# A change to a kernel

A Trainium2 kernel in raw Bass. Each change is traced through the code before it is run; then its result is given, and at the end why.

## The inputs

The reference program's inputs, by name, type and shape:

~~~text
L0_attn_x: float32 [2, 1024, 128]
L0_attn_Wg_w: float32 [128, 128]
L0_attn_Wg_b: float32 [128]
L0_attn_Wr_w: float32 [128, 128]
L0_attn_Wr_b: float32 [128]
L0_attn_Wk_w: float32 [128, 128]
L0_attn_Wk_b: float32 [128]
L0_attn_Wv_w: float32 [128, 128]
L0_attn_Wv_b: float32 [128]
L0_attn_Wo_w: float32 [128, 128]
L0_attn_Wo_b: float32 [128]
L0_attn_mg: float32 [128]
L0_attn_mr: float32 [128]
L0_attn_mk: float32 [128]
L0_attn_mv: float32 [128]
L0_attn_w: float32 [16, 8]
L0_attn_u: float32 [16, 8]
L0_ffn_Wqkv: float32 [6, 128, 3072]
L0_ffn_q_scale: float32 [6, 64]
L0_ffn_k_scale: float32 [6, 64]
L0_ffn_Wo: float32 [6, 1024, 128]
L0_ffn_ln_g: float32 [6, 128]
L0_ffn_ln_b: float32 [6, 128]
L0_ffn_W1: float32 [6, 128, 682]
L0_ffn_b1: float32 [6, 682]
L0_ffn_W2: float32 [6, 341, 128]
L0_ffn_b2: float32 [6, 128]
L0_c: float32 [2, 128]
L0_wmod: float32 [128, 768]
L1_attn_w_qkv: float32 [3072, 128]
L1_attn_w_out: float32 [128, 1024]
L1_attn_rel_bias: float32 [255, 16]
L1_ffn_gate_w: float32 [128, 8]
L1_ffn_w1: float32 [8, 128, 512]
L1_ffn_b1: float32 [8, 512]
L1_ffn_w2: float32 [8, 512, 128]
L1_ffn_b2: float32 [8, 128]
L1_c: float32 [2, 128]
L1_wmod: float32 [128, 768]
~~~

## The kernel

This version passes the check below. Parts that the changes do not touch are left out, as marked.

~~~python
from contextlib import ExitStack
import concourse.bass as bass
import concourse.mybir as mybir
F32 = mybir.dt.float32
BF16 = mybir.dt.bfloat16
F32R = mybir.dt.float32r
U32 = mybir.dt.uint32
ALU = mybir.AluOpType
ACT = mybir.ActivationFunctionType
AX = mybir.AxisListType
P = 128
B = 2
N = 1024
TOK = B * N
CH = 512
NCH = TOK // CH
PAD = 33
LAYERS = 6
HEADS = 16
HD = 64
PAIRS = HEADS // 2
WIN = 32
BLK = 128
WPB = BLK // WIN
SLOTS = TOK // BLK
INNER = HEADS * HD
FF = 341
FB = 3
FROWS = [128, 128, FF - 256]
EXPERTS = 8
EF = 512
EFB = EF // P
TB = TOK // P
LN_EPS = 1e-5
def build(nc, A, out):
    with ExitStack() as whole:
        def sb(name, shape, dt=F32, ctx=whole):
            return ctx.enter_context(nc.sbuf_tensor(name, shape, dt))
        def sem(name, ctx=whole):
            return ctx.enter_context(nc.semaphore(name))
        bank = whole.enter_context(nc.psum_tensor("bank", [P, 8, CH], F32))
# ... lines 42 to 44 left out
        ident = sb("ident", [P, P])
        mean_w = sb("mean_w", [P, P])
        eps = sb("eps", [P, 1])
        mod = sb("mod", [P, 2, 6, B])
        gate_a = sb("gate_a", [P, 2, 2, B])
        def x_chunk(c):
            return x_main[:, c // 2, (c % 2) * CH:(c % 2 + 1) * CH]
        def padded(t, c):
            return t[:, c // 2, PAD + (c % 2) * CH:PAD + (c % 2 + 1) * CH]
# ... lines 54 to 56 left out
def time_mixing_and_local(nc, A, sb, sem, bank, ident, mean_w, eps, x_main, h_in, h_mid, mod, gate_a):
    ALL = LAYERS * SLOTS
    PAIR = 2 * BLK
    CHUNKS = ALL // 2
    BLOCKS = SLOTS // 2
    WCH = 6
    WS = 10
    with ExitStack() as ctx:
        def buf(name, shape, dt=F32):
            return sb(f"lt_{name}", shape, dt, ctx=ctx)
        w_high = buf("w_high", [P, WS, CH], F32R)
        w_low = buf("w_low", [P, WS, CH], F32R)
# ... lines 69 to 78 left out
        center_w = buf("center_w", [P, P])
# ... lines 80 to 103 left out
        SV = (0, 1, 2)
        TURN = (3, 4, 5, 6)
        STAT = 7
# ... lines 107 to 113 left out
        S = type("S", (), sems)
# ... lines 115 to 120 left out
        STEPS = range(-4, ALL + 6)
        PARTS = 5
# ... lines 123 to 127 left out
        def batches(u):
            return (u,) if u < B else range(B)
        def last_flat(t, u):
            return t[:, 0:CH if u < B + 1 else PAIR]
# ... lines 132 to 142 left out
        T = type("T", (), t_sems)
# ... lines 144 to 155 left out
        stat = rows(prob[:, :, :, :, :].rearrange("p a h b k -> p (a h b k)"), NCH)
        mixed = v[:, :, :, :, :].rearrange("p r w h d -> p (r w h d)").rearrange("p (r i n) -> p r i n", r=2, i=4)
        diff, key = (rows(q_t[:, i, :, :].rearrange("p h t -> p (h t)"), 2) for i in range(2))
        acc = rows(prob_t[:, :, :, :].rearrange("p r h t -> p (r h t)"), NCH)
# ... lines 160 to 164 left out
        KEY, VALUE = (0, 0, 0, 0), (1, 1, 1, 1)
        RECEIVE, GATE = (2, 2, 0, 0), (3, 3, 1, 1)
        GROUP_MEAN, GROUP_VAR = (4, 4, 2, 2), (5, 5, 7, 7)
        OUTPUT, SECOND_VAR = (6, 6, 0, 0), (3, 3, 1, 1)
# ... lines 169 to 389 left out
                def split_low(k):
                    pool.wait_ge(S.w_high, k + 1)
                    pool.tensor_tensor(w_low[:, k % WS, :], w_raw[:, k % 2, :], w_high[:, k % WS, :].bitcast(F32),
                                       ALU.subtract).then_inc(S.w_low, 1)
# ... lines 394 to 587 left out
                def center(c):
                    pe.wait_ge(S.f_x, 32 * (c + 1))
                    if c >= 1:
                        pe.wait_ge(S.f_scaled, c)
                    pe.matmul(bank[:, STAT, 0:PAIR], center_w[:, :], f_x[:, :, :].rearrange("p b t -> p (b t)"),
                              start=True, stop=True).then_inc(S.f_mean, 1)
                def variance(c):
                    pe.wait_ge(S.f_squared, c + 1)
                    pe.matmul(bank[:, STAT, PAIR:2 * PAIR], mean_w[:, :], f_squares[:, :], start=True, stop=True)\
                      .then_inc(S.f_var, 1)
                def up(c, j):
                    r, m = c // BLOCKS % 2, FROWS[j]
                    if j == 0:
                        pe.wait_ge(S.f_normed, c + 1)
                    wait_free(pe, "up", c, j)
                    o = bank[0:m, turn_bank("up", c, j), :]
                    pe.matmul(o[:, 0:PAIR], w_1[:, r, FF + j * P:FF + j * P + m], f_norm[:, :], start=True, stop=True)
                    pe.matmul(o[:, PAIR:2 * PAIR], w_1[:, r, j * P:j * P + m], f_norm[:, :], start=True, stop=True)\
                      .then_inc(S.up, 1)
                def down(c):
                    pe.wait_ge(S.hidden, FB * (c + 1))
                    wait_free(pe, "down", c, 0)
                    for j in range(FB):
                        m = FROWS[j]
                        mm = pe.matmul(bank[:, turn_bank("down", c, 0), 0:PAIR], w_2[0:m, c // BLOCKS % 2, j, :],
                                       f_hid[0:m, j, :], start=j == 0, stop=j == FB - 1)
                    mm.then_inc(S.down, 1)
# ... lines 615 to 821 left out
                def split_high(k):
                    act.wait_ge(s_w[k % 2], 16 * (k // 2 + 1))
                    wait_place(act, k)
                    act.copy(w_high[:, k % WS, :], w_raw[:, k % 2, :]).then_inc(S.w_high, 1)
# ... lines 826 to 852 left out
                def empty_turned(g, j):
                    if g >= 2 and j == 0:
                        act.wait_ge(S.scores, g - 1)
                    act.wait_ge(S.turned, 4 * g + j + 1)
                    src = bank[:, turn_bank("turn", g, j), :].rearrange("p (h t) -> p h t", t=BLK)
                    if j < 2:
                        dst = q_t[:, g % 2, 4 * j:4 * j + 4, :]
                    else:
                        if j == 2 and has_look(g):
                            act.wait_ge(s_klook[g % 2], 16 * ((BLOCKS - 1) * (g // SLOTS) + g % SLOTS // 2))
                        elif j == 2 and g >= SLOTS:
                            act.wait_ge(S.k_cleared, 2 * (g // SLOTS - 1) + g % 2 + 1)
                        dst = k_t[:, g % 2, 4 * j - 8:4 * j - 4, WIN:WIN + BLK]
                    act.copy(dst, src).then_inc(S.turn_out, 1)
# ... lines 867 to 880 left out
                def square(c):
                    act.wait_ge(S.f_mean, c + 1)
                    act.activation(f_squares[:, :], bank[:, STAT, 0:PAIR], ACT.Square).then_inc(S.f_squared, 1)
                def inverse_dev(c):
                    act.wait_ge(S.f_var, c + 1)
                    act.activation(f_rstd[:, :], bank[:, STAT, PAIR:2 * PAIR], ACT.Ln, bias=eps[:, :]).then_inc(S.f_ln, 1)
                    act.wait_ge(S.f_ln, c + 1)
                    act.activation(f_rstd[:, :], f_rstd[:, :], ACT.Exp, scale=-0.5).then_inc(S.f_rstd, 1)
# ... lines 889 to 1159 left out
                    dve.scalar_tensor_tensor(out=f_hid[0:m, j, :], in0=bank[0:m, turn_bank("up", c, j), PAIR:2 * PAIR],
                                             scalar=lvec[0:m, c // BLOCKS % 2, 3 + j:4 + j], in1=f_gate[0:m, j, :],
                                             op0=ALU.add, op1=ALU.mult).then_inc(S.hidden, 1)
                def finish(c):
                    dve.wait_ge(S.down, c + 1)
                    if c % BLOCKS < BLOCKS - 1:
                        dve.wait_ge(s_x[(c + 1) % 2], 32 * ((c + 1) // 2 + 1))
                    dve.scalar_tensor_tensor(out=block(h_in, c),
                                             in0=bank[:, turn_bank("down", c, 0), 0:PAIR].rearrange("p (b t) -> p b t", b=B),
                                             scalar=lvec[:, c // BLOCKS % 2, 2:3], in1=block(h_mid, c),
                                             op0=ALU.add, op1=ALU.add).then_inc(S.ff_out, 1)
# ... lines 1171 to 1375 left out
def full_attention(nc, A, sb, sem, bank, ident, h_in, padded, x_chunk, mod):
    QB = N // P
    PER = B * QB
    UNITS = PAIRS * PER
    HALVES = PAIRS * B
    UPQ = 4
    QUADS = UNITS // UPQ
    QPH = QB // UPQ
    KB = N // 32
    JW = 256
    JPH = 12
    SCALE = HD ** -0.5
    with ExitStack() as ctx:
        def buf(name, shape, dt=F32):
            return sb(f"fa_{name}", shape, dt, ctx=ctx)
# ... lines 1391 to 1417 left out
        S = type("S", (), sems)
# ... lines 1419 to 1421 left out
        JOBS = ((1, 0), (1, 1), (1, 2), (1, 3), (0, 0), (0, 1), (2, 0), (2, 1), (2, 2), (2, 3), (0, 2), (0, 3))
        LOWS = [j for j in range(JPH) if JOBS[j][0] < 2]
        VALUES = [j for j in range(JPH) if JOBS[j][0] == 2]
# ... lines 1425 to 1472 left out
        STEPS = range(UNITS + 2 * UPQ)
        with nc.Block(no_gpsimd_drain=True) as block:
            @block.sync
            def _(sp):
                def load_w(p):
                    if p >= 2:
                        sp.wait_ge(S.proj, JPH * 2 * (p - 1))
                    sp.dma_start(w[:, p % 2, :, :], A["fa_w"][p]).then_inc(s_w[p % 2], 16)
                def load_w_out(p):
                    if p >= 2:
                        sp.wait_ge(S.out, 2 * UPQ * (p - 1))
                    sp.dma_start(w_out[:, p % 2, :], A["fa_wout"][p]).then_inc(s_wo[p % 2], 16)
                def load_rel(p):
                    if p >= 1:
                        sp.wait_ge(S.rel_low, p)
                    sp.dma_start(rel[:, :, :], A["fa_rel"][p]).then_inc(S.rel_in, 16)
                def place_v(half):
                    sp.wait_ge(S.v_tok, len(VALUES) * (half + 1))
                    if half >= 2:
                        sp.wait_ge(S.av, UPQ * QPH * (half - 1))
                    blocks = v[:, half % 2, :, :].rearrange("p (t i) d -> p t i d", i=UPQ)
                    for i in range(4):
                        for a in range(4):
                            exponents = 3 * (QB * half - 1) + 4 * i + a
                            if exponents > 0:
                                sp.wait_ge(S.probs, exponents)
                            sp.dma_start(blocks[32 * a:32 * a + 32, :, i, :], v_tok[32 * i:32 * i + 32, :, :])\
                              .then_inc(S.v, 16)
                load_w(0)
                sp.dma_start(anti_in[:, :], A["anti"]).then_inc(S.load, 16)
                load_rel(0)
                load_w_out(0)
                load_w(1)
                load_w_out(1)
                place_v(0)
                for half in range(1, HALVES):
                    if half % 2 == 1 and half // 2 + 2 < PAIRS:
                        load_w(half // 2 + 2)
                    place_v(half)
                    if half % 2 == 1 and half // 2 + 1 < PAIRS:
                        load_rel(half // 2 + 1)
                    if half % 2 == 0 and 2 <= half // 2 + 1 < PAIRS:
                        load_w_out(half // 2 + 1)
                sp.wait_ge(S.load, 16)
                for r in range(2):
                    sp.wait_ge(s_w[r], 16 * PAIRS // 2)
                    sp.wait_ge(s_wo[r], 16 * PAIRS // 2)
                sp.wait_ge(S.rel_in, 16 * PAIRS)
                sp.wait_ge(S.v, 256 * HALVES)
            @block.gpsimd
            def _(pool):
                def make_low(j):
                    half, i = j // JPH, j % JPH
                    kind, part = JOBS[i]
                    cols = slice(JW * part, JW * part + JW)
                    n = lows_done(half, LOWS.index(i))
                    pool.wait_ge(S.high, n + 1)
                    pool.tensor_tensor(qk_low[:, kind, half % 2, cols], raw[:, n % 4, :],
                                       qk_high[:, kind, half % 2, cols].bitcast(F32), ALU.subtract).then_inc(S.low, 1)
                def split_rel(p):
                    pool.wait_ge(S.rel_high, p + 1)
                    pool.tensor_tensor(rel_low[:, :, :], rel[:, :, :], rel_high[:, :, :].bitcast(F32), ALU.subtract)\
                        .then_inc(S.rel_low, 1)
                def widen(q):
                    pool.wait_ge(S.inv, q + 1)
                    if q >= 1:
                        pool.wait_ge(S.wide_t, q)
                    pool.tensor_copy(inv_wide[:, :, :, :], inv_sum[:, :, :].unsqueeze(3).to_broadcast([P, 2, UPQ, 32]))\
                        .then_inc(S.wide, 1)
                def divide(q):
                    pool.wait_ge(S.att, q + 1)
                    if q >= 2:
                        pool.wait_ge(S.out, 2 * (q - 1))
                    pool.tensor_tensor(att_t[:, q % 2, :].rearrange("p (u a r) -> p a u r", u=UPQ, a=4),
                                       att[:, :, :].rearrange("p a (u r) -> p a u r", u=UPQ),
                                       inv_all[:, :, :].rearrange("p a (u r) -> p a u r", u=UPQ),
                                       ALU.mult).then_inc(S.att_t, 1)
                def add(n):
                    pool.wait_ge(S.y, n + 1)
                    c = n // 2 % NCH
                    if n >= 2 * NCH:
                        pool.wait_ge(S.x, n - 2 * NCH + 1)
                    x = x_chunk(c)[:, n % 2 * JW:n % 2 * JW + JW]
                    pool.tensor_tensor(x, x, y[:, n % 2, :], ALU.add).then_inc(S.x, 1)
                pool.memset(mean_32[:, :], 1.0 / 32).then_inc(S.mean, 1)
                for i in LOWS:
                    make_low(i)
                for u in STEPS:
                    if u % UPQ == 1:
                        if weighed_at(u) is not None:
                            widen(weighed_at(u))
                        for n in outs_at(u):
                            add(n)
                    if u % UPQ == 3 and weighed_at(u) is not None:
                        divide(weighed_at(u))
                    for j in jobs_at(u):
                        if j % JPH in LOWS:
                            make_low(j)
                    if u % PER == 3 and u // PER < PAIRS:
                        split_rel(u // PER)
                pool.wait_ge(S.x, 2 * QUADS)
# ... lines 1574 to 1770 left out
            def _(dve):
                def ready_rel(p):
                    dve.wait_ge(S.rel_in, 16 * (p + 1))
                    for par in range(2):
                        dve.tensor_scalar(rel[:, par, 0:2 * P - 1], rel[:, par, 0:2 * P - 1], rel[:, par, 2 * P - 1:2 * P],
                                          None, ALU.subtract).then_inc(S.rel, 1)
                    dve.wait_ge(S.rel, 4 * p + 2)
                    for par in range(2):
                        dve.memset(rel[:, par, 2 * P - 1:2 * P], 0.0).then_inc(S.rel, 1)
                def maximum(u):
                    dve.wait_ge(S.scores, u + 1)
                    for par in range(2):
                        if u >= 2:
                            dve.wait_ge(S.probs, 3 * (u - 2) + 1 + 2 * par)
                        dve.tensor_reduce(neg_max[:, u % 2, par:par + 1],
                                          bank[:, 2 * par:2 * par + 2, :].rearrange("p a n -> p (a n)"),
                                          AX.X, ALU.max, negate=True).then_inc(S.negmax, 1)
                def turn(u):
                    q = u // UPQ
                    if u % UPQ == 0 and q >= 2:
                        dve.wait_ge(S.av, UPQ * (q - 1))
                    for par in range(2):
                        dve.wait_ge(S.probs, 3 * u + 1 + 2 * par)
                        dve.transpose(prob_t[:, q % 2, par, u % UPQ, :], prob[:, u % 2, par, :]).then_inc(S.turned, 1)
                def invert(q):
                    r = row_sum[:, q % 2, :, :]
                    dve.wait_ge(S.probs, 3 * UPQ * (q + 1))
                    dve.tensor_tensor(r[:, :, 1:2], r[:, :, 1:2], r[:, :, 2:3], ALU.add).then_inc(S.sums, 1)
                    dve.wait_ge(S.sums, q + 1)
                    if q >= 1:
                        dve.wait_ge(S.wide, q)
                    dve.reciprocal(inv_sum[:, :, :].rearrange("p a u -> p u a"), r[:, :, 0:2]).then_inc(S.inv, 1)
                def turn_inverse(q):
                    dve.wait_ge(S.wide, q + 1)
                    if q >= 1:
                        dve.wait_ge(S.inv_all, q)
                    dve.transpose(inv_t[:, :, :, :].rearrange("p a u r -> p (a u r)"),
                                  inv_wide[:, :, :, :].rearrange("p a u r -> p (a u r)")).then_inc(S.wide_t, 1)
                ready_rel(0)
                maximum(0)
                for u in STEPS:
                    s, q = u % UPQ, weighed_at(u)
                    if u + 1 < UNITS:
                        maximum(u + 1)
                    if u < UNITS:
                        turn(u)
                    if q is not None:
                        if s == 0:
                            invert(q)
                        elif s == 1:
                            turn_inverse(q)
                    if u % PER == 2 and 1 <= u // PER < PAIRS:
                        ready_rel(u // PER)
        nc.all_engine_barrier(sems_to_clear=range(min(numbers), max(numbers) + 1))
def experts(nc, A, sb, sem, bank, ident, mean_w, eps, h_in, x_main, mod, out):
    CHUNKS = EXPERTS * NCH
    with ExitStack() as ctx:
        def buf(name, shape, dt=F32):
            return sb(f"ex_{name}", shape, dt, ctx=ctx)
        center_w = buf("center_w", [P, P])
        stat = buf("stat", [P, NCH, CH])
        gate_w = buf("gate_w", [P, EXPERTS])
        b2_rows = buf("b2_rows", [EXPERTS, P])
        b2 = buf("b2", [P, EXPERTS])
        iota = buf("iota", [P, EXPERTS])
        logits = buf("logits", [P, TB, EXPERTS])
# ... lines 1837 to 1839 left out
        pick = buf("pick", [P, 2, TB, EXPERTS])
        wt = buf("wt", [P, 4, TB])
        cw = buf("cw", [P, TB, EXPERTS])
        cw_t = buf("cw_t", [EXPERTS, TOK])
        cw_all = buf("cw_all", [P, 2, NCH, CH])
        cw_kept = nc.dram_tensor("cw_kept", (EXPERTS, TOK), F32, kind="Internal").ap()
        w1 = buf("w1", [P, 2, EF])
        w1_high = buf("w1_high", [P, 2, EF], F32R)
        w1_low = buf("w1_low", [P, 2, EF], F32R)
        w2 = buf("w2", [P, 2, EFB, P])
        w2_high = buf("w2_high", [P, 2, EFB, P], F32R)
        w2_low = buf("w2_low", [P, 2, EFB, P], F32R)
# ... lines 1852 to 1856 left out
        hid_low = buf("hid_low", [P, 2, EFB, CH], F32R)
        part = buf("part", [P, CH])
        acc = buf("acc", [P, NCH, CH])
        y = buf("y", [P, NCH, 4, P])
        names = ("center mean squared var ln rstd scaled h gate b2 b2_turned b2_out iota w1_even w1_odd w2_even w2_odd b1_even b1_odd h_high h_low w_high w_low logits logits_out top index "
                 "index_f diff exp wt pick cw cw_turned cw_t cw_kept cw_even cw_odd up gelu high_even high_odd hid_low down part added done turned "
                 "y out").split()
        S = type("S", (), {n: sem(f"s_ex_{n}") for n in names})
        s_w1 = (S.w1_even, S.w1_odd)
        s_w2 = (S.w2_even, S.w2_odd)
        s_b1 = (S.b1_even, S.b1_odd)
        s_cw = (S.cw_even, S.cw_odd)
        UP, DOWN = (0, 1, 2, 3), (4, 5)
        def h_chunk(c):
            return h_in[:, c // 2, PAD + (c % 2) * CH:PAD + (c % 2) * CH + CH]
        def x_chunk(c):
            return x_main[:, c // 2, (c % 2) * CH:(c % 2) * CH + CH]
        with nc.Block(no_gpsimd_drain=True) as block:
            @block.sync
            def _(sp):
                def load_expert(e):
                    r = e % 2
                    if e >= 2:
                        sp.wait_ge(S.w_low, 2 * (e - 1))
                        sp.wait_ge(S.gelu, EFB * NCH * (e - 1))
                    sp.dma_start(w1[:, r, :], A["ex_w1"][e]).then_inc(s_w1[r], 16)
                    sp.dma_start(b1[:, r, :], A["ex_b1"][e]).then_inc(s_b1[r], 16)
                    sp.dma_start(w2[:, r, :, :], A["ex_w2"][e]).then_inc(s_w2[r], 16)
                def spread_weights(e):
                    if e >= 2:
                        sp.wait_ge(S.part, NCH * (e - 1))
                    sp.dma_start(cw_all[:, e % 2, :, :].rearrange("p c n -> p (c n)"),
                                 cw_kept[e:e + 1, :].to_broadcast([P, TOK])).then_inc(s_cw[e % 2], 16)
                sp.dma_start(gate_w[:, :], A["gate_w"]).then_inc(S.gate, 16)
                load_expert(0)
                sp.dma_start(iota[:, :], A["iota"]).then_inc(S.iota, 16)
                sp.dma_start(b2_rows[:, :], A["ex_b2"]).then_inc(S.b2, 16)
                load_expert(1)
                sp.wait_ge(S.cw_t, NCH)
                sp.dma_start(cw_kept, cw_t[:, :]).then_inc(S.cw_kept, 16)
                sp.wait_ge(S.cw_kept, 16)
                spread_weights(0)
                spread_weights(1)
                for e in range(2, EXPERTS):
                    load_expert(e)
                    spread_weights(e)
                rows = out.rearrange("b (t p) d -> p (b t) d", p=P)
                for c in range(NCH):
                    sp.wait_ge(S.y, c + 1)
                    sp.dma_start(rows[:, 4 * c:4 * c + 4, :], y[:, c, :, :]).then_inc(S.out, 16)
                for r in range(2):
                    for s in (s_w1, s_w2, s_b1, s_cw):
                        sp.wait_ge(s[r], 16 * EXPERTS // 2)
                for s in (S.gate, S.b2, S.iota):
                    sp.wait_ge(s, 16)
                sp.wait_ge(S.out, 16 * NCH)
            @block.gpsimd
            def _(pool):
                def split_low(e):
                    r = e % 2
                    pool.wait_ge(S.w_high, 2 * e + 1)
                    pool.tensor_tensor(w1_low[:, r, :], w1[:, r, :], w1_high[:, r, :].bitcast(F32), ALU.subtract)\
                        .then_inc(S.w_low, 1)
                    pool.wait_ge(S.w_high, 2 * e + 2)
                    pool.tensor_tensor(w2_low[:, r, :, :], w2[:, r, :, :], w2_high[:, r, :, :].bitcast(F32), ALU.subtract)\
                        .then_inc(S.w_low, 1)
                split_low(0)
                split_low(1)
                for e in range(2, EXPERTS):
                    split_low(e)
            @block.tensor
            def _(pe):
                def up(n):
                    e, c = n // NCH, n % NCH
                    if c == 0:
                        pe.wait_ge(S.w_low, 2 * e + 1)
                    if e == 0:
                        pe.wait_ge(S.h_low, c + 1)
                    if n == 0:
                        pe.wait_ge(S.scaled, NCH)
                    for j in range(EFB):
                        if n >= 1:
                            pe.wait_ge(S.gelu, EFB * (n - 1) + j + 1)
                        o, col = bank[:, UP[j], :], slice(j * P, (j + 1) * P)
                        pe.matmul(o, w1_high[:, e % 2, col], h_high[:, c, :], start=True, stop=False)
                        pe.matmul(o, w1_high[:, e % 2, col], h_low[:, c, :], start=False, stop=False)
                        pe.matmul(o, w1_low[:, e % 2, col], h_high[:, c, :], start=False, stop=True).then_inc(S.up, 1)
                def down(n):
                    e = n // NCH
                    if n % NCH == 0:
                        pe.wait_ge(S.w_low, 2 * e + 2)
                    if n >= 2:
                        pe.wait_ge(S.part, n - 1)
                    o = bank[:, DOWN[n % 2], :]
                    for j in range(EFB):
                        pe.wait_ge((S.high_even, S.high_odd)[j % 2], EFB // 2 * n + j // 2 + 1)
                        pe.matmul(o, w2_high[:, e % 2, j, :], hid_high[:, n % 2, j, :], start=j == 0, stop=False)
                        pe.matmul(o, w2_low[:, e % 2, j, :], hid_high[:, n % 2, j, :], start=False, stop=False)
                        pe.wait_ge(S.hid_low, EFB * n + j + 1)
                        mm = pe.matmul(o, w2_high[:, e % 2, j, :], hid_low[:, n % 2, j, :], start=False, stop=j == EFB - 1)
                    mm.then_inc(S.down, 1)
                def turn_weights():
                    pe.wait_ge(S.cw, 1)
                    pe.wait_ge(S.b2_out, 1)
                    for c in range(NCH):
                        if c >= 2:
                            pe.wait_ge(S.cw_t, c - 1)
                        for i in range(4):
                            mm = pe.transpose(bank[0:EXPERTS, 6 + c % 2, i * P:(i + 1) * P], cw[:, 4 * c + i, :], ident[:, :])
                        mm.then_inc(S.cw_turned, 1)
                def turn_out(c):
                    pe.wait_ge(S.done, c + 1)
                    if c >= 2:
                        pe.wait_ge(S.y, c - 1)
                    for i in range(4):
                        mm = pe.transpose(bank[:, 6 + c % 2, i * P:(i + 1) * P], acc[:, c, i * P:(i + 1) * P], ident[:, :])
                    mm.then_inc(S.turned, 1)
                pe.wait_ge(S.center, 1)
                for c in range(NCH):
                    pe.matmul(bank[:, c, :], center_w[:, :], x_chunk(c), start=True, stop=True).then_inc(S.mean, 1)
                for c in range(NCH):
                    pe.wait_ge(S.squared, c + 1)
                    if c >= 2:
                        pe.wait_ge(S.ln, c - 1)
                    pe.matmul(bank[:, 4 + c % 2, :], mean_w[:, :], stat[:, c, :], start=True, stop=True).then_inc(S.var, 1)
                pe.wait_ge(S.gate, 16)
                for t in range(TB):
                    if t % 4 == 0:
                        pe.wait_ge(S.h, t // 4 + 1)
                    mm = pe.matmul(bank[:, 6, t * EXPERTS:(t + 1) * EXPERTS], h_chunk(t // 4)[:, t % 4 * P:t % 4 * P + P],
                                   gate_w[:, :], start=True, stop=True)
                mm.then_inc(S.logits, 1)
                pe.wait_ge(S.b2, 16)
                pe.transpose(bank[:, 7, 0:EXPERTS], b2_rows[:, :], ident[0:EXPERTS, 0:EXPERTS])\
                  .then_inc(S.b2_turned, 1)
                up(0)
                for n in range(CHUNKS):
                    if n + 1 < CHUNKS:
                        up(n + 1)
                    if n == 0:
                        turn_weights()
                    down(n)
                    if n == CHUNKS - 1:
                        for c in range(NCH):
                            turn_out(c)
            @block.scalar
            def _(act):
                def split_high(e):
                    r = e % 2
                    act.wait_ge(s_w1[r], 16 * (e // 2 + 1))
                    if e >= 2:
                        act.wait_ge(S.up, EFB * NCH * (e - 1))
                    act.copy(w1_high[:, r, :], w1[:, r, :]).then_inc(S.w_high, 1)
                    act.wait_ge(s_w2[r], 16 * (e // 2 + 1))
                    if e >= 2:
                        act.wait_ge(S.down, NCH * (e - 1))
                    act.copy(w2_high[:, r, :, :], w2[:, r, :, :]).then_inc(S.w_high, 1)
                def gelu(n):
                    e, c = n // NCH, n % NCH
                    if c == 0:
                        act.wait_ge(s_b1[e % 2], 16 * (e // 2 + 1))
                    for j in range(EFB):
                        act.wait_ge(S.up, EFB * n + j + 1)
                        if n >= 2:
                            act.wait_ge(S.hid_low, EFB * (n - 2) + j + 1)
                        act.activation(hid[:, n % 2, j, :], bank[:, UP[j], :], ACT.Gelu, bias=b1[:, e % 2, j:j + 1])\
                           .then_inc(S.gelu, 1)
                        if j % 2 == 0:
                            act.wait_ge(S.gelu, EFB * n + j + 1)
                            if n >= 2:
                                act.wait_ge(S.down, n - 1)
                            act.copy(hid_high[:, n % 2, j, :], hid[:, n % 2, j, :]).then_inc(S.high_even, 1)
                def empty_turned(c):
                    act.wait_ge(S.turned, c + 1)
                    act.copy(y[:, c, :, :].rearrange("p t d -> p (t d)"), bank[:, 6 + c % 2, :]).then_inc(S.y, 1)
                act.preload_act_table_set("natural_log_exp_and_others")
                for c in range(NCH):
                    act.wait_ge(S.mean, c + 1)
                    act.activation(stat[:, c, :], bank[:, c, :], ACT.Square).then_inc(S.squared, 1)
                for c in range(NCH):
                    act.wait_ge(S.var, c + 1)
                    act.activation(stat[:, c, :], bank[:, 4 + c % 2, :], ACT.Ln, bias=eps[:, :]).then_inc(S.ln, 1)
                    act.wait_ge(S.ln, c + 1)
                    act.activation(stat[:, c, :], stat[:, c, :], ACT.Exp, scale=-0.5).then_inc(S.rstd, 1)
                split_high(0)
                for c in range(NCH):
                    act.wait_ge(S.h, c + 1)
                    act.copy(h_high[:, c, :], h_chunk(c)).then_inc(S.h_high, 1)
                act.wait_ge(S.diff, 1)
                act.activation(wt[:, 1, :], wt[:, 0, :], ACT.Exp).then_inc(S.exp, 1)
                for n in range(CHUNKS):
                    gelu(n)
                    if n == 1:
                        for c in range(NCH):
                            act.wait_ge(S.cw_turned, c + 1)
                            act.copy(cw_t[:, c * CH:(c + 1) * CH], bank[0:EXPERTS, 6 + c % 2, :]).then_inc(S.cw_t, 1)
                        split_high(1)
                    elif n % NCH == 1 and n // NCH + 1 < EXPERTS:
                        split_high(n // NCH + 1)
                for c in range(NCH):
                    empty_turned(c)
            @block.vector
            def _(dve):
                def route():
                    dve.wait_ge(S.logits, 1)
                    dve.tensor_copy(logits[:, :, :].rearrange("p t e -> p (t e)"), bank[:, 6, 0:TB * EXPERTS])\
                       .then_inc(S.logits_out, 1)
                    dve.wait_ge(S.b2_turned, 1)
                    dve.tensor_copy(b2[:, :], bank[:, 7, 0:EXPERTS]).then_inc(S.b2_out, 1)
                    dve.wait_ge(S.logits_out, 1)
                    for t in range(TB):
                        dve.max(top[:, t, :], logits[:, t, :]).then_inc(S.top, 1)
                    dve.wait_ge(S.top, TB)
                    dve.tensor_tensor(wt[:, 0, :], top[:, :, 1], top[:, :, 0], ALU.subtract).then_inc(S.diff, 1)
                    for t in range(TB):
                        dve.max_index(top_i[:, t, :], top[:, t, :], logits[:, t, :]).then_inc(S.index, 1)
                    dve.wait_ge(S.index, TB)
                    dve.tensor_copy(top_f[:, :, :], top_i[:, :, :]).then_inc(S.index_f, 1)
                    dve.wait_ge(S.exp, 1)
                    dve.tensor_scalar(wt[:, 2, :], wt[:, 1, :], 1.0, None, ALU.add).then_inc(S.wt, 1)
                    dve.wait_ge(S.wt, 1)
                    dve.reciprocal(wt[:, 2, :], wt[:, 2, :]).then_inc(S.wt, 1)
                    dve.wait_ge(S.wt, 2)
                    dve.tensor_tensor(wt[:, 3, :], wt[:, 1, :], wt[:, 2, :], ALU.mult).then_inc(S.wt, 1)
                    dve.wait_ge(S.index_f, 1)
                    dve.wait_ge(S.iota, 16)
                    for k in range(2):
                        dve.tensor_tensor(pick[:, k, :, :], top_f[:, :, k:k + 1].to_broadcast([P, TB, EXPERTS]),
                                          iota[:, :].unsqueeze(1).to_broadcast([P, TB, EXPERTS]), ALU.is_equal)\
                           .then_inc(S.pick, 1)
                    dve.wait_ge(S.wt, 3)
                    dve.wait_ge(S.pick, 2)
                    for k in range(2):
                        dve.tensor_tensor(pick[:, k, :, :], pick[:, k, :, :],
                                          wt[:, 2 + k, :].unsqueeze(2).to_broadcast([P, TB, EXPERTS]), ALU.mult)\
                           .then_inc(S.pick, 1)
                    dve.wait_ge(S.pick, 4)
                    dve.tensor_tensor(cw[:, :, :], pick[:, 0, :, :], pick[:, 1, :, :], ALU.add).then_inc(S.cw, 1)
                def split_hidden(n):
                    for j in range(EFB):
                        if n >= 2 and j == 0:
                            dve.wait_ge(S.down, n - 1)
                        if j % 2 == 0:
                            dve.wait_ge(S.high_even, EFB // 2 * n + j // 2 + 1)
                        else:
                            dve.wait_ge(S.gelu, EFB * n + j + 1)
                            dve.tensor_copy(hid_high[:, n % 2, j, :], hid[:, n % 2, j, :]).then_inc(S.high_odd, 1)
                            dve.wait_ge(S.high_odd, EFB // 2 * n + j // 2 + 1)
                        dve.tensor_tensor(hid_low[:, n % 2, j, :], hid[:, n % 2, j, :], hid_high[:, n % 2, j, :].bitcast(F32),
                                          ALU.subtract).then_inc(S.hid_low, 1)
                def weigh(n):
                    e, c = n // NCH, n % NCH
                    if c == 0:
                        dve.wait_ge(s_cw[e % 2], 16 * (e // 2 + 1))
                    if n == 0:
                        dve.wait_ge(S.b2_out, 1)
                    if n > NCH:
                        dve.wait_ge(S.added, n - NCH)
                    dve.wait_ge(S.down, n + 1)
                    dve.scalar_tensor_tensor(out=acc[:, c, :] if e == 0 else part[:, :], in0=bank[:, DOWN[n % 2], :],
                                             scalar=b2[:, e:e + 1], in1=cw_all[:, e % 2, c, :], op0=ALU.add, op1=ALU.mult)\
                       .then_inc(S.part, 1)
                    if e > 0:
                        dve.wait_ge(S.part, n + 1)
                        dve.tensor_tensor(acc[:, c, :], acc[:, c, :], part[:, :], ALU.add).then_inc(S.added, 1)
                def finish(c):
                    dve.wait_ge(S.added, CHUNKS - 2 * NCH + c + 1)
                    dve.scalar_tensor_tensor(out=acc[:, c, :], in0=acc[:, c, :], scalar=mod[:, 1, 5, c // 2:c // 2 + 1],
                                             in1=x_chunk(c), op0=ALU.mult, op1=ALU.add).then_inc(S.done, 1)
                dve.tensor_tensor(center_w[:, :], ident[:, :], mean_w[:, :], ALU.subtract).then_inc(S.center, 1)
                for c in range(NCH):
                    b = c // 2
                    dve.wait_ge(S.rstd, c + 1)
                    dve.scalar_tensor_tensor(out=stat[:, c, :], in0=bank[:, c, :], scalar=mod[:, 1, 4, b:b + 1],
                                             in1=stat[:, c, :], op0=ALU.mult, op1=ALU.mult).then_inc(S.scaled, 1)
                    dve.wait_ge(S.scaled, c + 1)
                    dve.tensor_scalar(h_chunk(c), stat[:, c, :], mod[:, 1, 3, b:b + 1], None, ALU.add).then_inc(S.h, 1)
                for c in range(NCH):
                    dve.wait_ge(S.h_high, c + 1)
                    dve.tensor_tensor(h_low[:, c, :], h_chunk(c), h_high[:, c, :].bitcast(F32), ALU.subtract).then_inc(S.h_low, 1)
                route()
                split_hidden(0)
                for n in range(CHUNKS):
                    if n + 1 < CHUNKS:
                        split_hidden(n + 1)
                    weigh(n)
                for c in range(NCH):
                    finish(c)
def _constants():
    import numpy as np
    f = np.float32
# ... lines 2148 to 2153 left out
    scale = np.power(base[None, :], power[:, None]).astype(f)
# ... lines 2155 to 2159 left out
    def blocks(a):
        return np.ascontiguousarray(a.reshape(N // P, P, 2 * HD).transpose(1, 0, 2))
# ... lines 2162 to 2168 left out
    return {
# ... lines 2170 to 2172 left out
        "iota": np.tile(np.arange(EXPERTS, dtype=f), (P, 1)),
    }
def _layout(d):
    import numpy as np
    c = np.ascontiguousarray
    def cat(*a):
        return c(np.stack(a, 1))
    def again(a):
        return c(np.concatenate([a, a[-1:]], 0))
    L = d
# ... lines 2183 to 2187 left out
    w2 = np.zeros((LAYERS, P, FB, P), np.float32)
# ... lines 2189 to 2216 left out
def kernel(**inputs):
# ... lines 2218 to 2224 left out
    for name, a in host.items():
        arrays[f"in_{name}_dram"] = _np.ascontiguousarray(a)
        aps[name] = nc.dram_tensor(f"in_{name}_dram", a.shape, _mybir.dt.from_np(a.dtype), kind="ExternalInput").ap()
    o = nc.dram_tensor("out_0_dram", (B, N, P), F32, kind="ExternalOutput").ap()
# ... lines 2229 to 2232 left out
~~~

## The check

Each version is built for the chip and then run in the instruction-level simulator with its race detector on. The run must end, and the outputs must be finite and agree with the reference within bounds. A version can fail by a data race, a semaphore race, a deadlock, NaN or inf, wrong values, a read of memory that it has not written, or a refusal by the build. The simulator fills memory that was never written with NaN and refuses most reads of bytes that still belong to an earlier tile.

## Change 1, to the kernel above

~~~diff
--- before.py
+++ after.py
@@ -1859,7 +1859,7 @@
         acc = buf("acc", [P, NCH, CH])
         y = buf("y", [P, NCH, 4, P])
         names = ("center mean squared var ln rstd scaled h gate b2 b2_turned b2_out iota w1_even w1_odd w2_even w2_odd b1_even b1_odd h_high h_low w_high w_low logits logits_out top index "
-                 "index_f diff exp wt pick cw cw_turned cw_t cw_kept cw_even cw_odd up gelu high_even high_odd hid_low down part added done turned "
+                 "index_f diff exp wt pick cw cw_turned cw_t cw_kept cw_even cw_odd up gelu high_even high_odd hid_low down part added last done turned w_first "
                  "y out").split()
         S = type("S", (), {n: sem(f"s_ex_{n}") for n in names})
         s_w1 = (S.w1_even, S.w1_odd)
@@ -1867,6 +1867,7 @@
         s_b1 = (S.b1_even, S.b1_odd)
         s_cw = (S.cw_even, S.cw_odd)
         UP, DOWN = (0, 1, 2, 3), (4, 5)
+        CENTER, VAR = (4, 5, 6, 7), (0, 1, 2, 3)
         def h_chunk(c):
             return h_in[:, c // 2, PAD + (c % 2) * CH:PAD + (c % 2) * CH + CH]
         def x_chunk(c):
@@ -1901,42 +1902,53 @@
                     load_expert(e)
                     spread_weights(e)
                 rows = out.rearrange("b (t p) d -> p (b t) d", p=P)
-                for c in range(NCH):
+                for c in range(NCH - 1):
                     sp.wait_ge(S.y, c + 1)
                     sp.dma_start(rows[:, 4 * c:4 * c + 4, :], y[:, c, :, :]).then_inc(S.out, 16)
+                c = NCH - 1
+                for i in range(2):
+                    sp.wait_ge(S.y, NCH + i)
+                    sp.dma_start(rows[:, 4 * c + 2 * i:4 * c + 2 * i + 2, :], y[:, c, 2 * i:2 * i + 2, :]).then_inc(S.out, 16)
                 for r in range(2):
                     for s in (s_w1, s_w2, s_b1, s_cw):
                         sp.wait_ge(s[r], 16 * EXPERTS // 2)
                 for s in (S.gate, S.b2, S.iota):
                     sp.wait_ge(s, 16)
-                sp.wait_ge(S.out, 16 * NCH)
+                sp.wait_ge(S.out, 16 * (NCH + 1))
             @block.gpsimd
             def _(pool):
                 def split_low(e):
                     r = e % 2
-                    pool.wait_ge(S.w_high, 2 * e + 1)
+                    pool.wait_ge(S.w_high, 2 * e - 1)
                     pool.tensor_tensor(w1_low[:, r, :], w1[:, r, :], w1_high[:, r, :].bitcast(F32), ALU.subtract)\
                         .then_inc(S.w_low, 1)
-                    pool.wait_ge(S.w_high, 2 * e + 2)
+                    pool.wait_ge(S.w_high, 2 * e)
                     pool.tensor_tensor(w2_low[:, r, :, :], w2[:, r, :, :], w2_high[:, r, :, :].bitcast(F32), ALU.subtract)\
                         .then_inc(S.w_low, 1)
-                split_low(0)
-                split_low(1)
-                for e in range(2, EXPERTS):
+                pool.wait_ge(s_w1[0], 16)
+                pool.tensor_copy(w1_high[:, 0, :], w1[:, 0, :]).then_inc(S.w_first, 1)
+                pool.wait_ge(S.w_first, 1)
+                pool.tensor_tensor(w1_low[:, 0, :], w1[:, 0, :], w1_high[:, 0, :].bitcast(F32), ALU.subtract).then_inc(S.w_low, 1)
+                pool.wait_ge(s_w2[0], 16)
+                pool.tensor_copy(w2_high[:, 0, :, :], w2[:, 0, :, :]).then_inc(S.w_first, 1)
+                pool.wait_ge(S.w_first, 2)
+                pool.tensor_tensor(w2_low[:, 0, :, :], w2[:, 0, :, :], w2_high[:, 0, :, :].bitcast(F32), ALU.subtract)\
+                    .then_inc(S.w_low, 1)
+                for e in range(1, EXPERTS):
                     split_low(e)
             @block.tensor
             def _(pe):
-                def up(n):
+                def up(n, js=range(EFB)):
                     e, c = n // NCH, n % NCH
                     if c == 0:
                         pe.wait_ge(S.w_low, 2 * e + 1)
                     if e == 0:
                         pe.wait_ge(S.h_low, c + 1)
-                    if n == 0:
-                        pe.wait_ge(S.scaled, NCH)
-                    for j in range(EFB):
+                    for j in js:
                         if n >= 1:
                             pe.wait_ge(S.gelu, EFB * (n - 1) + j + 1)
+                        else:
+                            pe.wait_ge(S.ln, j + 1)
                         o, col = bank[:, UP[j], :], slice(j * P, (j + 1) * P)
                         pe.matmul(o, w1_high[:, e % 2, col], h_high[:, c, :], start=True, stop=False)
                         pe.matmul(o, w1_high[:, e % 2, col], h_low[:, c, :], start=False, stop=False)
@@ -1947,6 +1959,10 @@
                         pe.wait_ge(S.w_low, 2 * e + 2)
                     if n >= 2:
                         pe.wait_ge(S.part, n - 1)
+                    elif n == 0:
+                        pe.wait_ge(S.logits_out, 1)
+                    else:
+                        pe.wait_ge(S.b2_out, 1)
                     o = bank[:, DOWN[n % 2], :]
                     for j in range(EFB):
                         pe.wait_ge((S.high_even, S.high_odd)[j % 2], EFB // 2 * n + j // 2 + 1)
@@ -1957,7 +1973,7 @@
                     mm.then_inc(S.down, 1)
                 def turn_weights():
                     pe.wait_ge(S.cw, 1)
-                    pe.wait_ge(S.b2_out, 1)
+                    pe.wait_ge(S.scaled, NCH)
                     for c in range(NCH):
                         if c >= 2:
                             pe.wait_ge(S.cw_t, c - 1)
@@ -1969,36 +1985,49 @@
                     if c >= 2:
                         pe.wait_ge(S.y, c - 1)
                     for i in range(4):
-                        mm = pe.transpose(bank[:, 6 + c % 2, i * P:(i + 1) * P], acc[:, c, i * P:(i + 1) * P], ident[:, :])
-                    mm.then_inc(S.turned, 1)
+                        if c == NCH - 1 and i == 2:
+                            pe.wait_ge(S.done, NCH + 1)
+                            pe.wait_ge(S.gelu, EFB * (CHUNKS - 1) + 1)
+                        at = UP[0] if c == NCH - 1 and i >= 2 else 6 + c % 2
+                        mm = pe.transpose(bank[:, at, i * P:(i + 1) * P], acc[:, c, i * P:(i + 1) * P], ident[:, :])
+                        if i == 3 or c == NCH - 1 and i == 1:
+                            mm.then_inc(S.turned, 1)
+                def center(c):
+                    pe.matmul(bank[:, CENTER[c], :], center_w[:, :], x_chunk(c), start=True, stop=True).then_inc(S.mean, 1)
+                def variance(c):
+                    pe.wait_ge(S.squared, c + 1)
+                    pe.matmul(bank[:, VAR[c], :], mean_w[:, :], stat[:, c, :], start=True, stop=True).then_inc(S.var, 1)
+                def gate_logits(c):
+                    pe.wait_ge(S.h, c + 1)
+                    for t in range(4 * c, 4 * c + 4):
+                        mm = pe.matmul(bank[:, 4, t * EXPERTS:(t + 1) * EXPERTS], h_chunk(c)[:, t % 4 * P:t % 4 * P + P],
+                                       gate_w[:, :], start=True, stop=True)
+                    mm.then_inc(S.logits, 1)
                 pe.wait_ge(S.center, 1)
+                center(0)
+                center(1)
+                variance(0)
+                center(2)
+                variance(1)
+                center(3)
+                variance(2)
+                variance(3)
+                pe.wait_ge(S.gate, 16)
                 for c in range(NCH):
-                    pe.matmul(bank[:, c, :], center_w[:, :], x_chunk(c), start=True, stop=True).then_inc(S.mean, 1)
-                for c in range(NCH):
-                    pe.wait_ge(S.squared, c + 1)
-                    if c >= 2:
-                        pe.wait_ge(S.ln, c - 1)
-                    pe.matmul(bank[:, 4 + c % 2, :], mean_w[:, :], stat[:, c, :], start=True, stop=True).then_inc(S.var, 1)
-                pe.wait_ge(S.gate, 16)
-                for t in range(TB):
-                    if t % 4 == 0:
-                        pe.wait_ge(S.h, t // 4 + 1)
-                    mm = pe.matmul(bank[:, 6, t * EXPERTS:(t + 1) * EXPERTS], h_chunk(t // 4)[:, t % 4 * P:t % 4 * P + P],
-                                   gate_w[:, :], start=True, stop=True)
-                mm.then_inc(S.logits, 1)
+                    gate_logits(c)
+                    up(0, (c,))
                 pe.wait_ge(S.b2, 16)
-                pe.transpose(bank[:, 7, 0:EXPERTS], b2_rows[:, :], ident[0:EXPERTS, 0:EXPERTS])\
+                pe.transpose(bank[:, 5, 0:EXPERTS], b2_rows[:, :], ident[0:EXPERTS, 0:EXPERTS])\
                   .then_inc(S.b2_turned, 1)
-                up(0)
                 for n in range(CHUNKS):
                     if n + 1 < CHUNKS:
                         up(n + 1)
                     if n == 0:
                         turn_weights()
                     down(n)
-                    if n == CHUNKS - 1:
-                        for c in range(NCH):
-                            turn_out(c)
+                    if n > CHUNKS - NCH:
+                        turn_out(n - (CHUNKS - NCH) - 1)
+                turn_out(NCH - 1)
             @block.scalar
             def _(act):
                 def split_high(e):
@@ -2027,21 +2056,38 @@
                                 act.wait_ge(S.down, n - 1)
                             act.copy(hid_high[:, n % 2, j, :], hid[:, n % 2, j, :]).then_inc(S.high_even, 1)
                 def empty_turned(c):
-                    act.wait_ge(S.turned, c + 1)
-                    act.copy(y[:, c, :, :].rearrange("p t d -> p (t d)"), bank[:, 6 + c % 2, :]).then_inc(S.y, 1)
+                    if c < NCH - 1:
+                        act.wait_ge(S.turned, c + 1)
+                        act.copy(y[:, c, :, :].rearrange("p t d -> p (t d)"), bank[:, 6 + c % 2, :]).then_inc(S.y, 1)
+                        return
+                    for i in range(2):
+                        act.wait_ge(S.turned, c + 1 + i)
+                        act.copy(y[:, c, 2 * i:2 * i + 2, :].rearrange("p t d -> p (t d)"),
+                                 bank[:, (6 + c % 2, UP[0])[i], 2 * i * P:2 * i * P + 2 * P]).then_inc(S.y, 1)
                 act.preload_act_table_set("natural_log_exp_and_others")
-                for c in range(NCH):
+                def square(c):
                     act.wait_ge(S.mean, c + 1)
-                    act.activation(stat[:, c, :], bank[:, c, :], ACT.Square).then_inc(S.squared, 1)
-                for c in range(NCH):
+                    act.activation(stat[:, c, :], bank[:, CENTER[c], :], ACT.Square).then_inc(S.squared, 1)
+                def inverse_dev(c):
                     act.wait_ge(S.var, c + 1)
-                    act.activation(stat[:, c, :], bank[:, 4 + c % 2, :], ACT.Ln, bias=eps[:, :]).then_inc(S.ln, 1)
+                    act.activation(stat[:, c, :], bank[:, VAR[c], :], ACT.Ln, bias=eps[:, :]).then_inc(S.ln, 1)
                     act.wait_ge(S.ln, c + 1)
                     act.activation(stat[:, c, :], stat[:, c, :], ACT.Exp, scale=-0.5).then_inc(S.rstd, 1)
-                split_high(0)
-                for c in range(NCH):
+                def round_tokens(c):
                     act.wait_ge(S.h, c + 1)
                     act.copy(h_high[:, c, :], h_chunk(c)).then_inc(S.h_high, 1)
+                square(0)
+                square(1)
+                inverse_dev(0)
+                square(2)
+                inverse_dev(1)
+                square(3)
+                round_tokens(0)
+                inverse_dev(2)
+                round_tokens(1)
+                inverse_dev(3)
+                round_tokens(2)
+                round_tokens(3)
                 act.wait_ge(S.diff, 1)
                 act.activation(wt[:, 1, :], wt[:, 0, :], ACT.Exp).then_inc(S.exp, 1)
                 for n in range(CHUNKS):
@@ -2058,11 +2104,11 @@
             @block.vector
             def _(dve):
                 def route():
-                    dve.wait_ge(S.logits, 1)
-                    dve.tensor_copy(logits[:, :, :].rearrange("p t e -> p (t e)"), bank[:, 6, 0:TB * EXPERTS])\
+                    dve.wait_ge(S.logits, NCH)
+                    dve.tensor_copy(logits[:, :, :].rearrange("p t e -> p (t e)"), bank[:, 4, 0:TB * EXPERTS])\
                        .then_inc(S.logits_out, 1)
                     dve.wait_ge(S.b2_turned, 1)
-                    dve.tensor_copy(b2[:, :], bank[:, 7, 0:EXPERTS]).then_inc(S.b2_out, 1)
+                    dve.tensor_copy(b2[:, :], bank[:, 5, 0:EXPERTS]).then_inc(S.b2_out, 1)
                     dve.wait_ge(S.logits_out, 1)
                     for t in range(TB):
                         dve.max(top[:, t, :], logits[:, t, :]).then_inc(S.top, 1)
@@ -2123,25 +2169,55 @@
                     dve.wait_ge(S.added, CHUNKS - 2 * NCH + c + 1)
                     dve.scalar_tensor_tensor(out=acc[:, c, :], in0=acc[:, c, :], scalar=mod[:, 1, 5, c // 2:c // 2 + 1],
                                              in1=x_chunk(c), op0=ALU.mult, op1=ALU.add).then_inc(S.done, 1)
+                def finish_ahead(c):
+                    g = mod[:, 1, 5, c // 2:c // 2 + 1]
+                    dve.wait_ge(S.added, CHUNKS - 2 * NCH)
+                    dve.scalar_tensor_tensor(out=acc[:, c, :], in0=acc[:, c, :], scalar=g, in1=x_chunk(c), op0=ALU.mult,
+                                             op1=ALU.add).then_inc(S.last, 1)
+                    dve.tensor_scalar(cw_all[:, 1, c, :], cw_all[:, 1, c, :], g, None, ALU.mult).then_inc(S.last, 1)
+                def weigh_last(c):
+                    e, n = EXPERTS - 1, CHUNKS - 1
+                    dve.wait_ge(S.added, n - NCH)
+                    dve.wait_ge(S.last, 2)
+                    dve.wait_ge(S.down, n + 1)
+                    for i in range(2):
+                        o = slice(2 * P * i, 2 * P * i + 2 * P)
+                        dve.scalar_tensor_tensor(out=part[:, o], in0=bank[:, DOWN[n % 2], o], scalar=b2[:, e:e + 1],
+                                                 in1=cw_all[:, 1, c, o], op0=ALU.add, op1=ALU.mult).then_inc(S.part, 1)
+                        dve.wait_ge(S.part, n + 1 + i)
+                        dve.tensor_tensor(acc[:, c, o], acc[:, c, o], part[:, o], ALU.add).then_inc(S.done, 1)
                 dve.tensor_tensor(center_w[:, :], ident[:, :], mean_w[:, :], ALU.subtract).then_inc(S.center, 1)
-                for c in range(NCH):
+                def scale(c):
                     b = c // 2
                     dve.wait_ge(S.rstd, c + 1)
-                    dve.scalar_tensor_tensor(out=stat[:, c, :], in0=bank[:, c, :], scalar=mod[:, 1, 4, b:b + 1],
+                    dve.scalar_tensor_tensor(out=stat[:, c, :], in0=bank[:, CENTER[c], :], scalar=mod[:, 1, 4, b:b + 1],
                                              in1=stat[:, c, :], op0=ALU.mult, op1=ALU.mult).then_inc(S.scaled, 1)
                     dve.wait_ge(S.scaled, c + 1)
                     dve.tensor_scalar(h_chunk(c), stat[:, c, :], mod[:, 1, 3, b:b + 1], None, ALU.add).then_inc(S.h, 1)
-                for c in range(NCH):
+                def split_tokens(c):
                     dve.wait_ge(S.h_high, c + 1)
                     dve.tensor_tensor(h_low[:, c, :], h_chunk(c), h_high[:, c, :].bitcast(F32), ALU.subtract).then_inc(S.h_low, 1)
+                scale(0)
+                scale(1)
+                split_tokens(0)
+                scale(2)
+                split_tokens(1)
+                scale(3)
+                split_tokens(2)
+                split_tokens(3)
                 route()
                 split_hidden(0)
                 for n in range(CHUNKS):
                     if n + 1 < CHUNKS:
                         split_hidden(n + 1)
-                    weigh(n)
-                for c in range(NCH):
-                    finish(c)
+                    if n < CHUNKS - 1:
+                        weigh(n)
+                    else:
+                        weigh_last(NCH - 1)
+                    if CHUNKS - NCH <= n < CHUNKS - 1:
+                        finish(n - (CHUNKS - NCH))
+                    if n == CHUNKS - NCH:
+                        finish_ahead(NCH - 1)
 def _constants():
     import numpy as np
     f = np.float32
~~~

### Trace

1. Hunks in order.
 - Names: semaphores `last` and `w_first` are added.
 - `CENTER=(4,5,6,7)` and `VAR=(0,1,2,3)` are added.
 - sync: the last chunk of y is stored in two halves, and the final `S.out` wait becomes 16*5.
 - gpsimd: expert 0 is rounded on Pool, and `split_low(e)` waits on `S.w_high` drop by 2.
 - tensor: `up` takes `js`. Its `S.scaled` wait becomes `S.ln` per bank for n=0. `down` gains waits for n=0 and 1. `turn_weights` waits on `S.scaled`. `turn_out` splits its last chunk over banks 7 and 0. Center and variance are interleaved, and gate with `up(0)`, with logits in bank 4 and b2 in bank 5.
 - scalar: square, inverse_dev and round_tokens are interleaved, `split_high(0)` is removed, and `empty_turned` is split.
 - vector: bank moves, `finish_ahead`, `weigh_last`, and scale/split_tokens interleaving.

2. Pool, expert 0. `pool.tensor_copy(w1_high[:, 0, :], w1[:, 0, :])` follows `s_w1[0]>=16`. Can 16 be met by another load? `load_expert(2)` uses the same semaphore but waits `S.w_low >= 2`, which needs both expert 0 splits. The F32R output of a copy is the rounding form ACT already uses, and the subtraction waits on `w_first`. All operands are SBUF.

3. Does `split_low(e)` count correctly? ACT's `split_high` now runs for e=1..7, so expert 1 gives `w_high` 1 and 2, and the waits are 2e-1=1 and 2e=2. At e=7 they are 13 and 14, matching ACT's total of 14. `w_low` still counts 2 per expert. Does w1_low for e=2 overwrite operands in use? `split_high(2)` waits `S.up >= 16` before `w_high` 3 and `S.down >= 4` before `w_high` 4; Pool follows these.

4. `load_expert(e)` overwrites w1 and w2 after `w_low >= 2(e-1)`. For e=2 that is 2, when Pool has finished reading expert 0 in order. Is ACT still reading expert 0? It no longer does. For e=3, `w_low >= 4` implies `w_high` 2, hence ACT's reads of expert 1 are over.

5. Center and variance. Banks 4..7 hold centers and 0..3 variances, all distinct. ACT `square(c)` writes stat[c] and PE variance(c) waits `squared >= c+1`. `inverse_dev(c)` waits `var >= c+1`, then overwrites stat[c]. PE order: center 0, 1, variance 0 (squared 1), center 2, variance 1, center 3, variance 2, variance 3. ACT order: square 0, 1, inverse 0 (var 1), square 2 (mean 3), inverse 1 (var 2), square 3 (mean 4), `round_tokens(0)` (h 1), inverse 2. DVE's scale(0) needs rstd 1. No cycle appears. Banks of center matmuls are not shared with earlier accesses within this block; the former block is closed by a barrier on its printed end.

6. Same-bank overlap between ACT and DVE on center banks: `square(c)` reads bank 4+c, and scale(c) reads it after `rstd >= c+1`, which follows square(c) through variance. DVE's own order: scale 0, 1, then `split_tokens(0)` waiting `h_high` 1, which ACT issues after square(3). ACT reaches it with h 1 given. Then scale(2) waits rstd 3, issued after `round_tokens(0)`. `split_tokens(1)` needs `h_high` 2, after inverse 2. scale(3) needs rstd 4, which follows `round_tokens(1)` (h 2, done). This closes.

7. `gate_logits(0)` writes bank 4 after `h >= 1`; scale(0)'s read of bank 4 completed, since `h` follows `scaled >= 1`. Later `gate_logits(c)` also writes bank 4, with no reader until `logits >= NCH`=4. Each is start=True on its own 8 columns and nothing accumulates, so clearing the bits leaves data.

8. `up(0,(c,))` on bank c. For n=0 the wait is `S.ln >= j+1`, so ACT's Ln read of VAR[j] is complete before j is overwritten. `S.h_low >= c+1` uses c = n % NCH = 0, hence 1. `w_low >= 1`. Does PE blocking here starve anything? `up(0,(0,))` needs `h_low` 1, from `split_tokens(0)`, after scale(1); its chain does not need the gate matmuls. `up(0,(1,))` needs `ln` 2. Variances were all issued earlier. No cycle. `S.up` increments 1..4 in order j=0..3.

9. b2 transpose into bank 5: scale(1) reads bank 5. PE's last gate wait was `h >= 4`, so all scales are complete. DVE reads bank 5 after `b2_turned`. Is there a conflict of `down(1)` with bank 5? `down(1)` waits `b2_out`, and `down(0)` on bank 4 waits `logits_out`. Both come from `route()`, which follows split_tokens. `route` waits `S.exp`, from ACT after `diff`, before gelu. Fine.

10. Main loop start: up(1) waits `gelu >= j+1`; ACT reaches gelu(0) after Exp on `diff`, supplied by route. `h_low >= 2` is given. `turn_weights` waits `cw` and `scaled >= 4` for banks 6 and 7 (centers 2, 3 read). Bank 6 at c=2 waits `cw_t >= 1`, as before. ACT gelu(0), gelu(1): gelu(1) needs up 8, issued before `turn_weights`. ACT's `hid_high` in gelu(1) has n<2, so no down wait. Then `cw_t` copies. `cw` depends on DVE `route`, before `split_hidden`. Closed. `down(0)` follows; `split_high(1)` has no waits for e<2 other than loads.

11. Is w1_high for expert 1 early enough? Previously also after gelu(1); `up(4)` needs `w_low` 3, supplied by `split_high(1)`, with PE at n=3. ACT between does gelu(2), which needs `hid_low` and up(2), all earlier. Good.

12. Tail on DVE, CHUNKS=32. n=28: weigh(28), then `finish(0)` waits `added >= 32-8+0+1`=25. `added` starts at n=4: chunk n gives n-3, so weigh(28) gives 25. `finish(1)` after n=29 waits 26, and finish(2) waits 27. The acc write `finish_ahead(3)` waits `added >= 24`, meaning chunk n=27, the last before 31 to add to acc[3] (27 % 4 = 3). Right.

13. `finish_ahead` scales `cw_all[:, 1, 3, :]` in place. Was expert 7 (7 % 2 = 1) loaded? weigh(28) waited `s_cw[1] >= 64` (16*(3+1)), the final load into that slot. weigh(31) alone uses c=3 of it. The value is acc*g + x + (down+b2)*cw*g, equal to (acc + part)*g + x. x_chunk(3) is only read. `last` reaches 2, and `weigh_last` waits 2.

14. `weigh_last`: `added >= 31-4`=27 is met by weigh(30), protecting part. i=0: `part` goes to 32, waiting n+1+0=32 after 31 earlier increments; i=1 waits 33. Each half is a separate column range. `done` from finishes is 3, then halves give 4 and 5. Is `S.part` waited elsewhere beyond 31? `down(31)` waits 30; `spread_weights(7)` waits 24. No mistaken meeting, as one engine makes the increments in order.

15. `turn_out(c)`: at n=29,30,31 PE calls 0,1,2 after down(n), then `turn_out(3)`. `done >= c+1`: `finish(0)` occurs after weigh(28) and needs no later PE work except DVE's `split_hidden(29)`, whose up(29) and gelu(29) precede down(29). At n=29 PE waits `done` 1: DVE reaches finish(0) after `split_hidden(29)` and weigh(28) from down(28). No cycle. At n=30: `done` 2 after weigh(29), with `split_hidden(30)` from up(30), issued. At n=31: `turn_out(2)` waits `done` 3 after `split_hidden(31)`, weigh(30); and `S.y >= 1`. `y` 1 comes from ACT's `empty_turned(0)`, which follows gelu(31); gelu(31) waits `down >= 30` and `hid_low`, issued already. No cycle.

16. `turn_out(3)`: `done >= 4`, `y >= 2`, transposes i=0,1 into bank 7, then increments `turned` to 4. Bank 7's prior reader is `empty_turned(1)`, covered by `y >= 2`. i=2 waits `done >= 5` and `gelu >= 4*31+1`=125, the Gelu read of bank 0 for n=31. Then `at`=bank 0, columns 256..511; `turned` 5. ACT reads bank 7 columns 0..255 after 4, bank 0 columns 256..511 after 5. Different banks, so no collision.

17. Does `done >= 4` prove the first half of acc[3] only? Transposes i=0,1 read columns 0..255, the first half. DVE then writes columns 256..511, disjoint. Sync waits `y >= 4` and 5, storing tiles 12-13 and 14-15; `S.out` totals 80, matching 16*5. Is `part` half i=1 read of bank 5 against bank 7 or 0 writes? Separate banks.

18. Did removing waits expose another race? `h_chunk` is written by DVE and read by ACT and PE after `S.h`. stat[c] is written by scale after `rstd`; ACT's next work is on other chunks. The old `b2_out` wait in `turn_weights` guarded bank 7, which b2 no longer uses. For weigh's `b2` read, the printed `b2_out` wait remains. ident reaches PE as before.

19. SBUF: no buffer grows. Two semaphores are added to the block; the printed names number about 53, under the 256 on the core, of which some are reserved, even with the few outside. ACT's removed `split_high(0)` took the `s_w1[0]` wait for expert 0; Pool now has it, and expert 2 waits 32 on ACT.

20. No fault was found. The riskiest new access is PE's write to bank 0 in `turn_out(3)`, closed by `pe.wait_ge(S.gelu, EFB * (CHUNKS - 1) + 1)`. Next is the early `up(0)` over the variance banks, closed by `pe.wait_ge(S.ln, j + 1)`. The forecast is a pass.

Verdict before the run: it passes the check (chance of passing: 85 in 100).

### Result

The version passed the check.

## Why change 1 passed

A near version failed with a semaphore race:

~~~text
SemaphoreRace: Activation (I-52759) increments semaphore 200:s_ex_w_high from 2 to 3 and is not ordered after Pool (I-51368)'s wait for it >= 2, which can be met by Pool (I-51366) (incremented it to 2) and also by this update: on hardware the wait may pass after either.
~~~

From that version to this one (the hunks that bear on the fault; 2 others are left out):

~~~diff
--- before.py
+++ after.py
@@ -1860,5 +1860,5 @@
         y = buf("y", [P, NCH, 4, P])
         names = ("center mean squared var ln rstd scaled h gate b2 b2_turned b2_out iota w1_even w1_odd w2_even w2_odd b1_even b1_odd h_high h_low w_high w_low logits logits_out top index "
-                 "index_f diff exp wt pick cw cw_turned cw_t cw_kept cw_even cw_odd up gelu high_even high_odd hid_low down part added last done turned "
+                 "index_f diff exp wt pick cw cw_turned cw_t cw_kept cw_even cw_odd up gelu high_even high_odd hid_low down part added last done turned w_first "
                  "y out").split()
         S = type("S", (), {n: sem(f"s_ex_{n}") for n in names})
@@ -1920,17 +1920,17 @@
                 def split_low(e):
                     r = e % 2
-                    pool.wait_ge(S.w_high, 2 * e + 1)
+                    pool.wait_ge(S.w_high, 2 * e - 1)
                     pool.tensor_tensor(w1_low[:, r, :], w1[:, r, :], w1_high[:, r, :].bitcast(F32), ALU.subtract)\
                         .then_inc(S.w_low, 1)
-                    pool.wait_ge(S.w_high, 2 * e + 2)
+                    pool.wait_ge(S.w_high, 2 * e)
                     pool.tensor_tensor(w2_low[:, r, :, :], w2[:, r, :, :], w2_high[:, r, :, :].bitcast(F32), ALU.subtract)\
                         .then_inc(S.w_low, 1)
                 pool.wait_ge(s_w1[0], 16)
-                pool.tensor_copy(w1_high[:, 0, :], w1[:, 0, :]).then_inc(S.w_high, 1)
-                pool.wait_ge(S.w_high, 1)
+                pool.tensor_copy(w1_high[:, 0, :], w1[:, 0, :]).then_inc(S.w_first, 1)
+                pool.wait_ge(S.w_first, 1)
                 pool.tensor_tensor(w1_low[:, 0, :], w1[:, 0, :], w1_high[:, 0, :].bitcast(F32), ALU.subtract).then_inc(S.w_low, 1)
                 pool.wait_ge(s_w2[0], 16)
-                pool.tensor_copy(w2_high[:, 0, :, :], w2[:, 0, :, :]).then_inc(S.w_high, 1)
-                pool.wait_ge(S.w_high, 2)
+                pool.tensor_copy(w2_high[:, 0, :, :], w2[:, 0, :, :]).then_inc(S.w_first, 1)
+                pool.wait_ge(S.w_first, 2)
                 pool.tensor_tensor(w2_low[:, 0, :, :], w2[:, 0, :, :], w2_high[:, 0, :, :].bitcast(F32), ALU.subtract)\
                     .then_inc(S.w_low, 1)
~~~

The place most likely to break is expert 0's weight rounding, which moved from Activation to Pool while Activation still rounds experts 1 to 7. The rule behind the message: an increment that a wait did not count, and by which the wait can also be met, must be ordered after the wait or after the increments that the wait counted.

In the near version Pool's copies of `w1_high` and `w2_high` incremented `S.w_high`, and Pool waited `pool.wait_ge(S.w_high, 2)` before its second subtraction. Activation's first copy in `split_high(1)` increments the same semaphore. The message reports that update, from 2 to 3, as unordered with Pool's wait.

The printed code agrees. `split_high(1)` runs after `gelu(1)` and the `cw_t` copies, which need only `S.w_low` 1 through `up`; `w_low` 2 is first demanded by `down(0)`, later on PE. So Activation could supply the second count before Pool's `w2_high` copy finished, and the subtraction could read it early (not run).

This version gives Pool its own `S.w_first`, waited at 1 and 2. `S.w_high` then has Activation alone as incrementer, and `split_low(e)` waits `2 * e - 1` and `2 * e`: 1 and 2 for expert 1, 13 and 14 for expert 7. In the original kernel Activation made every `w_high` increment.

On a chip. No chip run of this version is shown, and a pass in the simulator leaves that open.

The trace in hindsight. The forecast was right. Steps 2 and 3 decided it: `w_first` for Pool's own copies, and Activation's 14 increments of `w_high` matching the lowered waits. The trace did not state that sharing `w_high` would be a race, and named the bank 0 write as riskiest instead.

Step 11 holds false words, and step 19 is loose in its count. Step 11, "`w_low` 3, supplied by `split_high(1)`": Pool's `split_low(1)` increments `w_low` to 3, after `w_high` 1. Step 19, "about 53": the printed names number 52. Its "the few outside" is doubtful: the message numbers `s_ex_w_high` 200, and it is only the 22nd of those names.

The pass settles, for the checker, the doubts over ordering in steps 5 to 10 and the tail in steps 12 to 17.

To carry over. When part of a producer's work moves to another engine, check that each increment a wait does not count is ordered after that wait or after the increments it counts. If such an increment is ordered after neither, a separate semaphore and recounted waits keep the counts unambiguous.
